# A change to a kernel

A Trainium2 kernel in raw Bass for eight cores. Each change is traced through the code before it is run; then its result is given, and at the end why.

## The inputs

From the reference program:

~~~python
kernel_name = 'mk_recurrent_d1_jaxref_2048_3717c6'
~~~

The reference program's inputs, by name, type and shape, before any split over the cores:

~~~text
L0_attn_x: float32 [4, 4096, 2048]
L0_attn_nu_log: float32 [256]
L0_attn_theta_log: float32 [256]
L0_attn_B_re: float32 [256, 2048]
L0_attn_B_im: float32 [256, 2048]
L0_attn_C_re: float32 [2048, 256]
L0_attn_C_im: float32 [2048, 256]
L0_attn_D: float32 [2048]
L0_ffn_w_router: float32 [2048]
L0_ffn_b_router: float32 []
L0_ffn_norm1_w: float32 [2048]
L0_ffn_wv: float32 [2048, 2048]
L0_ffn_bv: float32 [2048]
L0_ffn_wo: float32 [2048, 2048]
L0_ffn_norm2_w: float32 [2048]
L0_ffn_w_gate: float32 [2048, 5632]
L0_ffn_w_up: float32 [2048, 5632]
L0_ffn_w_down: float32 [5632, 2048]
~~~

## The kernel

This version passes the check below. Parts that the changes do not touch are left out, as marked.

~~~python
import numpy as np
import contextlib
import concourse.bass as bass
import concourse.mybir as mybir
from concourse.bass_utils import run_bass_kernel_spmd
F32 = mybir.dt.float32
BF16 = mybir.dt.bfloat16
U8 = mybir.dt.uint8
AL = mybir.AluOpType
AF = mybir.ActivationFunctionType
D = 2048
NK = 16
T = 2048
TS = 1024
NSUB = 2
FFC = 44
NG = 2
NR = 5
NWT = 32 + 2 * FFC + 3 * NK
L = 512
NCH = T // L
INV_D = float(np.float32(1.0 / D))
TWOPI = float(np.float32(2 * np.pi))
PI = float(np.pi)
C_NU, C_TH, C_MAG, C_COS, C_SIN = 0, 2, 4, 6, 8
C_S1, C_S2 = 10, 12
C_SW = 14
C_GR, C_GIM = 16, 18
C_BS = 20
C_T1, C_GAM = 24, 26
C_WR, C_WI = 28, 30
STARTS = [5, 8, 10, 12, 14, 16, 19, 21]
def stream_tile(w):
    if w < 64:
        return w % 32
    return 32 + (w - 64) % (NWT - 32)
def w_p3(s, e):
    return 32 * s + e
def w_p4(s, d):
    return 32 * s + NK + d
def w_p5(s, j):
    return 64 + (NWT - 32) * s + 2 * j
def w_p6(s, d):
    return 64 + (NWT - 32) * s + 2 * FFC + 3 * d
def unit_bank(u):
    return [0, 1, 2, 3, 6, 4, 5][u % 7] if u < 32 else (u - 32) % 6
def unit_ahead(u):
    return max(w for w in range(u) if unit_bank(w) == unit_bank(u))
DVE_CAST = [2, 5, 8, 11, 14]
NCA = NK - len(DVE_CAST)
def act_casts(k):
    return k + 1 - dve_casts(k)
def dve_casts(k):
    return len([t for t in DVE_CAST if t <= k])
def gu_pair(s, n):
    return n % 3 if s == 0 else (n + 2) % 4
def dn_bank(d):
    return 4 if d % 2 == 0 else 0
def xh_no(s, d):
    if s == 0:
        return d if d < 8 else None
    return None if 4 <= d < 10 else 8 + d if d < 4 else 2 + d
def hsq_no(s, d):
    return NK + NK * s + d
def st_tiles(e):
    return [] if e < 3 or e > 12 else [e - 3] if e < 7 else [2 * e - 10, 2 * e - 9]
NB_TILES = [0, 3, 3, 3, 4, 1, 2, 5, 3, 3, 5]
def nb_tiles(j):
    return range(sum(NB_TILES[:j]), sum(NB_TILES[:j + 1]))
R_START = 24
def u_units(c):
    return 2 * c
def build_nc():
    nc = bass.Bass("TRN2", target_bir_lowering=False)
    xT = nc.dram_tensor("xT", [D, T], F32, kind="ExternalInput")
    xNB = nc.dram_tensor("xNB", [D, T], F32, kind="ExternalInput")
    xTok = nc.dram_tensor("xTok", [TS, D], F32, kind="ExternalInput")
    xNBTok = nc.dram_tensor("xNBTok", [T, D], F32, kind="ExternalInput")
    wst = nc.dram_tensor("wst", [NWT, 128, 2048], F32, kind="ExternalInput")
    Bcat = nc.dram_tensor("Bcat", [128, NK * 512], F32, kind="ExternalInput")
    vparams = nc.dram_tensor("vparams", [128, 64], F32, kind="ExternalInput")
    router_w = nc.dram_tensor("router_w", [128, 16], F32, kind="ExternalInput")
    lru_in = nc.dram_tensor("lru_in", [128, 4], F32, kind="ExternalInput")
    brouter = nc.dram_tensor("brouter", [128, 1], F32, kind="ExternalInput")
    cmask = nc.dram_tensor("cmask", [128, 1], F32, kind="ExternalInput")
    out_d = nc.dram_tensor("out", [D, T], F32, kind="ExternalOutput")
    hsp = nc.dram_tensor("hspill", [D, T], F32)
    rowsp = nc.dram_tensor("rowspill", [3, TS], F32)
    nbrow = nc.dram_tensor("nbrow", [2 * NCH, L], F32)
    m_bc = nc.alloc_sbuf_tensor("m_bc", [128, T], F32)
    r_bc = nc.alloc_sbuf_tensor("r_bc", [128, T], F32)
    rr1_bc = nc.alloc_sbuf_tensor("rr1_bc", [128, T], F32)
    mask_bc = nc.alloc_sbuf_tensor("mask_bc", [128, T], U8)
    Hbf = nc.alloc_sbuf_tensor("Hbf", [128, 4 * T], BF16)
    vp = nc.alloc_sbuf_tensor("vp", [128, 64], F32)
    small = nc.alloc_sbuf_tensor("small", [128, 32], F32)
    ones_f = nc.alloc_sbuf_tensor("ones_f", [128, 128], F32)
    ones_bf = nc.alloc_sbuf_tensor("ones_bf", [128, 128], BF16)
    negones_bf = nc.alloc_sbuf_tensor("negones_bf", [128, 1], BF16)
    cmask_sb = nc.alloc_sbuf_tensor("cmask_sb", [128, 1], F32)
    br_sb = nc.alloc_sbuf_tensor("br_sb", [128, 1], F32)
    sw_sb = nc.alloc_sbuf_tensor("sw_sb", [128, 16], F32)
    tm = nc.alloc_sbuf_tensor("tm", [128, 80], F32)
    sw_t = nc.alloc_sbuf_tensor("sw_t", [128, 16], F32)
    arena = nc.alloc_sbuf_tensor("arena", [128, 164 * 256], F32)
    arena_bf = arena.ap().bitcast(BF16)
    def arF(off_kb, cols):
        return arena[:, off_kb * 256:off_kb * 256 + cols]
    def arB(off_kb, cols):
        return arena_bf[:, off_kb * 512:off_kb * 512 + cols]
    ps = [nc.alloc_psum_tensor("ps%d" % i, [128, 512], F32) for i in range(8)]
    x0 = [arF(4 * k, TS) for k in range(NK)]
    v_pl = [Hbf[:, e * TS:(e + 1) * TS] if e < 8 else arB(2 * e, TS) for e in range(NK)]
    h2_pl = [arB(32 + 2 * k, TS) for k in range(NK)]
    h1_pl = [arB(64 + 2 * k, TS) for k in range(NK)]
    ff_pl = [arB(2 * j if j < 16 else 96 + 2 * (j - 16) if j < 28 else 64 + 2 * (j - 28), TS)
             for j in range(FFC)]
    xl = [arF(o, TS) for o in (96, 100, 0, 4, 8, 12)]
    hr0 = [arF(104, TS), arF(108, TS)]
    accS = arF(104, TS)
    rowQ = arF(112, TS)
    xh = [arF(120 + 4 * i, TS) for i in range(4)]
    hsq = [arB(136, TS), arB(138, TS)]
    gx = [arF(136, 512), arF(138, 512)]
    t5 = [arF(140, 512), arF(142, 512)]
    ring = [arB(144 + 4 * i, 2048) for i in range(NR)]
    w1n = arB(109, 2 * NK)
    cpair, negc = tm[:, 16:18], tm[:, 0:NK]
    rms2 = [rr1_bc[:, s * TS:(s + 1) * TS] for s in range(NSUB)]
    hr1 = rr1_bc[:, 0:TS]
    tab = arF(112, 4 * L)
    Rre = [tab[:, 2 * g * L:(2 * g + 1) * L] for g in range(NG)]
    Rim = [tab[:, (2 * g + 1) * L:(2 * g + 2) * L] for g in range(NG)]
    tA, tB = arF(136, 256), arF(137, 256)
    bcat = arB(64, NK * 512)
    up_all = arF(80, 4 * L)
    upl = [up_all[:, i * L:(i + 1) * L] for i in range(4)]
    cpl = [arF(88 + 2 * i, L) for i in range(4)]
    pT = [rr1_bc[:, 0:L], rr1_bc[:, L:2 * L]]
    xc = [arB(120, NK * L), arB(96, NK * L)]
    nbt = [arF(24, 1024), arF(28, 1024)]
    nbst = arF(22, 12 * 32)
    nbtm = [tm[:, 8 * c:8 * c + 8] for c in range(NCH)]
    st1, mv1 = arF(104, 12 * NK), arF(108, 16)
    nbm, nbr = arF(136, L), arF(138, L)
    xc_buf = [0, 1, 0, 1, 0, 0, 0, 0]
    xc_use = [1, 1, 2, 2, 3, 4, 5, 6]
    es = contextlib.ExitStack()
    def sem(name):
        return es.enter_context(nc.semaphore(name))
    vp_in = sem("vp_in")
    small_in = sem("small_in")
    x0_in = [sem("x0_in%d" % i) for i in range(NK)]
    xl_in = [sem("xl_in%d" % i) for i in range(6)]
    rt_in = [sem("rt_in0"), sem("rt_in1")]
    xh_in = [sem("xh_in%d" % i) for i in range(4)]
    hr_in = [sem("hr_in0"), sem("hr_in1"), sem("hr_in2")]
    x6_in = [sem("x6_in0"), sem("x6_in1")]
    h6_in = [sem("h6_in0"), sem("h6_in1")]
# ... lines 160 to 189 left out
    rt_acc = sem("rt_acc")
    r_mm = sem("r_mm")
    mask_rdy = sem("mask_rdy")
    xl_sub = sem("xl_sub")
    h1_rdy = sem("h1_rdy")
    h1_dve = sem("h1_dve")
    p_mm = sem("p_mm")
    p_ev = sem("p_ev")
    v_rdy = sem("v_rdy")
    hsq_rdy = sem("hsq_rdy")
    hsq_mm = sem("hsq_mm")
    rms_dve = sem("rms_dve")
    rms_rdy = sem("rms_rdy")
    h2_tt = sem("h2_tt")
    h2_rdy = sem("h2_rdy")
    bs_mm = sem("bs_mm")
    bs_ev = sem("bs_ev")
    nbt_in = [sem("nbt_in0"), sem("nbt_in1")]
    nb_acc = sem("nb_acc")
    nrow_out = sem("nrow_out")
    nb_in = sem("nb_in")
    nb_free = sem("nb_free")
    u_mm = sem("u_mm")
    u_ev = sem("u_ev")
    nb_var = sem("nb_var")
    nb_root = sem("nb_root")
    h_made = sem("h_made")
    g_mm = sem("g_mm")
    up_mm = sem("up_mm")
    silu_rdy = sem("silu_rdy")
    ff_rdy = sem("ff_rdy")
    dn_mm = sem("dn_mm")
    ps_free = sem("ps_free")
    sel_rdy = sem("sel_rdy")
    g_rdy = sem("g_rdy")
    ep_done = sem("ep_done")
    def smc(c, w=1):
        return small[:, c:c + w]
    def o_tile(s, d):
        if xh_no(s, d) is None:
            return x0[d] if s == 0 else xl[(2 * NK + d - 4) % 6]
        return xh[xh_no(s, d) % 4]
    def spill_sem(s, d):
        if xh_no(s, d) is None:
            return (spilled_x0, 128) if s == 0 else (spilled_xl[d - 4], 16)
        return spilled[xh_no(s, d) % 4], 16 * (xh_no(s, d) // 4 + 1)
    def tensor(E):
        def weights(w):
            E.wait_ge(w_in[w % NR], 16 * (w // NR + 1))
            return ring[w % NR]
        def square_sum(n, bank, first, last):
            E.wait_ge(hsq_rdy, n + 1)
            for q in range(2):
                mm = E.matmul(ps[bank + q][:, :], ones_bf[:, :], hsq[n % 2][:, q * 512:(q + 1) * 512],
                              start=first, stop=last)
            mm.then_inc(hsq_mm, 1)
        def x_sum():
            E.wait_ge(acc_rdy, 1)
            for q in range(2):
                E.matmul(ps[6 + q][:, :], ones_f[:, :], accS[:, q * 512:(q + 1) * 512],
                         start=True, stop=True).then_inc(sm_mm, 1)
        def u_pair(c, pr):
            buf = xc[xc_buf[c]]
            E.wait_ge(u_ev, u_units(c) + pr)
            for i in range(2):
                for k in range(NK):
                    if i == 0 and k % 4 == 0:
                        E.wait_ge(xc_in[xc_buf[c]][k // 4], 16 * xc_use[c])
                    p = k * 512 + (pr + 2 * i) * 128
                    mm = E.matmul(ps[6 + i][:, :], bcat[:, p:p + 128], buf[:, k * L:(k + 1) * L],
                                  start=k == 0, stop=k == NK - 1)
            mm.then_inc(u_mm, 1)
        def b_sums():
            E.wait_ge(b_in, 16)
            for pl in range(4):
                for k in range(NK):
                    p = k * 512 + pl * 128
                    mm = E.matmul(ps[6][:, pl:pl + 1], bcat[:, p:p + 128], negones_bf[:, :],
                                  start=k == 0, stop=k == NK - 1)
            mm.then_inc(bs_mm, 1)
        def c_sum(e, wt):
            for k in range(NK):
                mm = E.matmul(ps[7][:, 2 * e:2 * e + 2], wt[:, k * 128:(k + 1) * 128], w1n[:, 2 * k:2 * k + 2],
                              start=k == 0, stop=k == NK - 1)
            mm.then_inc(c_mm, 1)
# ... lines 275 to 279 left out
        for k in range(NK):
# ... lines 281 to 284 left out
            for u in range(4):
                mm = E.matmul(ps[unit_bank(u)][:, :], first[u // 2][:, k * 128:(k + 1) * 128],
                              h1_pl[k][:, u % 2 * 512:(u % 2 + 1) * 512], start=k == 0, stop=k == NK - 1)
                if k == NK - 1:
                    mm.then_inc(p_mm, 1)
            square_sum(k, 4, k == 0, k == NK - 1)
        E.wait_ge(c_rd, 2)
        x_sum()
        for s in range(NSUB):
            for e in range(2 if s == 0 else 0, NK):
# ... lines 295 to 297 left out
                for q in range(2):
# ... lines 299 to 303 left out
                    for k in range(NK):
                        if s == 1 and e == 0 and q == 0:
                            E.wait_ge(h1_rdy, NCA + k + 1)
                        mm = E.matmul(ps[unit_bank(u)][:, :], wt[:, k * 128:(k + 1) * 128],
                                      h1_pl[k][:, q * 512:(q + 1) * 512], start=k == 0, stop=k == NK - 1)
                    mm.then_inc(p_mm, 1)
                    if s == 0 and q == 0:
                        if e >= 4:
# ... lines 312 to 315 left out
            for d in range(NK):
                wt = weights(w_p4(s, d))
                for q in range(2):
                    u = 64 * s + 32 + 2 * d + q
                    E.wait_ge(p_ev, unit_ahead(u) + 1)
                    for e in range(NK):
                        if d == 0:
                            E.wait_ge(v_rdy, 32 * s + 2 * e + q + 1)
                        mm = E.matmul(ps[unit_bank(u)][:, :], wt[:, e * 128:(e + 1) * 128],
                                      v_pl[e][:, q * 512:(q + 1) * 512], start=e == 0, stop=e == NK - 1)
                    mm.then_inc(p_mm, 1)
                if d >= 2:
                    if d == 2 and s == 0:
# ... lines 329 to 332 left out
        for s in range(NSUB):
            for j in range(FFC):
                wg = weights(w_p5(s, j))
                if j == 0:
                    E.wait_ge(h2_rdy, NK * (s + 1))
# ... lines 338 to 357 left out
                if s == 0 and j == 2:
                    E.wait_ge(rms_dve, 2)
                    b_sums()
                if s == 0 and j == STARTS[0]:
                    E.wait_ge(bs_ev, 1)
                if s == 0 and j - 1 in STARTS:
                    u_pair(STARTS.index(j - 1), 1)
                if s == 0 and j == R_START:
                    E.wait_ge(u_ev, u_units(2 * NCH))
                    E.wait_ge(w_sum, 1)
                    E.matmul(ps[6][:, 0:1], ones_f[:, :], sw_t[:, 0:1], start=True, stop=True).then_inc(s2_mm, 1)
                if s == 0 and j - R_START - NK in (0, 1):
# ... lines 370 to 375 left out
                    mm.then_inc(r_mm, 1)
                wu = weights(w_p5(s, j) + 1)
                for q in range(2):
                    bank = 2 * gu_pair(s, 2 * j + q) + 1
# ... lines 380 to 382 left out
                    mm.then_inc(up_mm, 1)
                if s == 0 and j in STARTS:
                    u_pair(STARTS.index(j), 0)
            for d in range(NK):
                b0 = dn_bank(d)
                for q in range(2):
# ... lines 389 to 394 left out
                    if s == 0 and d == 0:
                        E.wait_ge(u_ev, u_units(2 * NCH))
                    for t in range(3):
                        wd = weights(w_p6(s, d) + t)
# ... lines 399 to 413 left out
    def vector(E):
# ... lines 415 to 438 left out
        def mean_of_first():
            for q in range(2):
                cc = q * 512
                E.wait_ge(sm_mm, q + 1)
                mm = E.tensor_single_scalar(m_bc[:, cc:cc + 512], ps[6 + q][:, :], INV_D, AL.mult)
            mm.then_inc(m_rdy, 1)
            E.drain()
# ... lines 446 to 458 left out
        def scale_of_first():
            for q in range(2):
                cs = slice(q * 512, (q + 1) * 512)
                E.tensor_single_scalar(r_bc[:, cs], r_bc[:, cs], 1e-5, AL.add)
            E.drain()
            for q in range(2):
                cs = slice(q * 512, (q + 1) * 512)
                E.reciprocal(r_bc[:, cs], r_bc[:, cs]).then_inc(r_dve, 1)
        def c_read(e):
            E.wait_ge(c_mm, 2 if e < 2 else max(e + 1, 4))
            E.tensor_copy(cpair, ps[7][:, 2 * e:2 * e + 2]).then_inc(c_rd, 1)
            E.drain()
            E.tensor_tensor(negc[:, e:e + 1], cpair[:, 0:1], cpair[:, 1:2], AL.add)
            E.drain()
        var, t0, rv = tm[:, 24:32], tm[:, 32:40], tm[:, 48:56]
        rc, rc2 = tm[:, 56:64], tm[:, 64:72]
        def token_var():
            for i in range(8):
                E.bn_aggr(mv1[:, 2 * i:2 * i + 2], st1[:, 24 * i:24 * i + 24])
            E.drain()
            E.tensor_copy(tm[:, 72:80], mv1[:, 0:16:2])
            E.tensor_copy(var, mv1[:, 1:16:2])
            E.drain()
# ... lines 482 to 492 left out
        def router_acc(t):
            k, acc = t % NK, xh[2 + t // NK]
            E.wait_ge(rt_in[t % 2], 16 * (t // 2 + 1))
            if k == 0:
                E.tensor_single_scalar(acc, xh[t % 2], sw_sb[:, 0:1], AL.mult).then_inc(rt_acc, 1)
            else:
                E.scalar_tensor_tensor(acc, xh[t % 2], sw_sb[:, k:k + 1], acc, AL.mult, AL.add).then_inc(rt_acc, 1)
            E.drain()
        def router_mask(s):
            E.wait_ge(r_mm, s + 1)
            for q in range(2):
                cs = slice(s * TS + q * 512, s * TS + (q + 1) * 512)
                E.scalar_tensor_tensor(pT[q], m_bc[:, cs], smc(C_SW), ps[6 + q][:, :], AL.mult, AL.subtract)
            E.drain()
            for q in range(2):
                cs = slice(s * TS + q * 512, s * TS + (q + 1) * 512)
                E.tensor_tensor(pT[q], pT[q], r_bc[:, cs], AL.mult)
            E.drain()
            for q in range(2):
                cs = slice(s * TS + q * 512, s * TS + (q + 1) * 512)
                mm = E.tensor_single_scalar(mask_bc[:, cs], pT[q], br_sb[:, 0:1], AL.is_lt)
            mm.then_inc(mask_rdy, 1)
        def h1_sub(k):
            n = NK + k
            E.wait_ge(xl_in[n % 6], 16 * (n // 6 + 1))
            E.tensor_tensor(xl[n % 6], xl[n % 6], m_bc[:, TS:2 * TS], AL.subtract).then_inc(xl_sub, 1)
        def rms_of(s):
            E.wait_ge(hsq_mm, hsq_no(s, NK))
            for q in range(2):
                E.tensor_scalar(rms2[s][:, q * 512:(q + 1) * 512], ps[6 + q][:, :], INV_D, 1e-6, AL.mult, AL.add)
            E.drain()
            E.reciprocal(rms2[s][:, 0:512], rms2[s][:, 0:512])
            E.reciprocal(rms2[s][:, 512:1024], rms2[s][:, 512:1024])
            E.drain().then_inc(rms_dve, 1)
        def h2_scale(s, i):
            if s == 1:
                E.wait_ge(hr_in[2], 16 * (i + 1))
                E.tensor_tensor(hr1, hr1, rms2[1], AL.mult).then_inc(h2_tt, 1)
                return
            buf = hr0[i % 2]
            src = x0[NK - 1 - i] if i < 8 else buf
            if i >= 8:
                E.wait_ge(hr_in[i % 2], 16 * ((i - 8) // 2 + 1))
            elif i >= 2:
                E.wait_ge(h2_rdy, i - 1)
            E.tensor_tensor(buf, src, rms2[0], AL.mult).then_inc(h2_tt, 1)
        def table_level(t):
            g, n = t % 2, 2 << (t // 2)
# ... lines 541 to 571 left out
        re_one, im_one = slice(1, 4 * L, 2 * L), slice(L + 1, 4 * L, 2 * L)
        def chunk_turn():
            a, b, c, d = tab[:, re_end], tab[:, im_end], tab[:, re_one], tab[:, im_one]
            E.tensor_tensor(smc(C_WR, 2), a, c, AL.mult)
            E.tensor_tensor(smc(C_S1, 2), b, d, AL.mult)
            E.tensor_tensor(smc(C_WI, 2), a, d, AL.mult)
            E.tensor_tensor(smc(C_S2, 2), b, c, AL.mult)
            E.drain()
            E.tensor_tensor(smc(C_WR, 2), smc(C_WR, 2), smc(C_S1, 2), AL.subtract)
            E.tensor_tensor(smc(C_WI, 2), smc(C_WI, 2), smc(C_S2, 2), AL.add)
            E.drain()
            E.tensor_single_scalar(smc(C_WI, 2), smc(C_WI, 2), -1.0, AL.mult)
            E.drain()
        def token_sums(out, tile):
            E.bn_stats(out[:, 0:6], tile[:, 0:512])
            return E.bn_stats(out[:, 6:12], tile[:, 512:1024])
        def nb_var_of(c):
            E.drain()
            for i in range(4):
                E.bn_aggr(tm[:, 32 + 2 * i:34 + 2 * i], nbst[:, 96 * c + 24 * i:96 * c + 24 * i + 24])
            E.drain()
            E.tensor_copy(nbtm[c][:, 0:4], tm[:, 32:40:2])
            E.tensor_single_scalar(nbtm[c][:, 4:8], tm[:, 33:40:2], 1e-5, AL.add)
            E.drain()
            E.reciprocal(nbtm[c][:, 4:8], nbtm[c][:, 4:8])
            E.drain().then_inc(nb_var, 1)
        def u_out(c, g):
            E.wait_ge(u_mm, u_units(c) + g + 1)
            if c < NCH and g == 0:
                E.wait_ge(nb_in, 32 * (c + 1))
            cc = (c % NCH) * L
            mb, rb = (nbm, nbr) if c < NCH else (m_bc[:, cc:cc + L], r_bc[:, cc:cc + L])
            E.scalar_tensor_tensor(upl[2 * g], mb, smc(C_BS + 2 * g), ps[6][:, :], AL.mult, AL.add)
            E.scalar_tensor_tensor(upl[2 * g + 1], mb, smc(C_BS + 2 * g + 1), ps[7][:, :],
                                   AL.mult, AL.add).then_inc(u_ev, 1)
            E.drain()
            E.tensor_tensor(upl[2 * g], upl[2 * g], rb, AL.mult)
            mm = E.tensor_tensor(upl[2 * g + 1], upl[2 * g + 1], rb, AL.mult)
            if c < NCH and g == 1:
                mm.then_inc(nb_free, 1)
            E.drain()
        def turn(g):
            ur, ui, cr, ci = upl[2 * g], upl[2 * g + 1], cpl[2 * g], cpl[2 * g + 1]
            E.tensor_tensor(pT[0], ur, Rre[g], AL.mult)
            E.tensor_tensor(cr, ui, Rim[g], AL.mult)
            E.tensor_tensor(pT[1], ur, Rim[g], AL.mult)
            E.tensor_tensor(ci, ui, Rre[g], AL.mult)
            E.drain()
            E.tensor_tensor(cr, pT[0], cr, AL.subtract)
            E.tensor_tensor(ci, pT[1], ci, AL.add)
            E.drain()
        def scan(c):
# ... lines 624 to 626 left out
            E.drain()
            if c == 2 * NCH - 1:
                return
            gr, gi = up_all[:, re_end], up_all[:, im_end]
# ... lines 631 to 637 left out
            E.drain()
            if c == NCH - 1:
                E.tensor_single_scalar(smc(C_GR, 2), smc(C_GR, 2), cmask_sb[:, 0:1], AL.mult)
                E.tensor_single_scalar(smc(C_GIM, 2), smc(C_GIM, 2), cmask_sb[:, 0:1], AL.mult)
                E.drain()
        def turn_back(c, g):
            gr, gi = upl[2 * g], upl[2 * g + 1]
            cc = (c % NCH) * L
            hr = Hbf[:, 2 * g * T + cc:2 * g * T + cc + L]
            hi = Hbf[:, (2 * g + 1) * T + cc:(2 * g + 1) * T + cc + L]
# ... lines 648 to 676 left out
        for s in range(NSUB):
            c0 = s * TS
            for e in range(NK):
# ... lines 680 to 683 left out
                for q in range(2):
                    n = 32 * s + 2 * e + q
                    u = 64 * s + 2 * e + q
                    cc = c0 + q * 512
                    E.wait_ge(p_mm, u + 1)
                    if n >= 2:
                        E.wait_ge(v_rdy, n - 1)
# ... lines 691 to 700 left out
                if s == 0:
                    for t in st_tiles(e):
                        E.wait_ge(xl_in[t % 6], 16 * (t // 6 + 1))
                        token_sums(st1[:, 12 * t:12 * t + 12], xl[t % 6]).then_inc(st_acc, 1)
                    if e in (4, 6, 8, 10):
                        decay_part(e // 2 - 2)
# ... lines 707 to 719 left out
            for d in range(NK):
# ... lines 721 to 731 left out
                    E.wait_ge(xl_in[m % 6], 16 * (m // 6 + 1))
                E.tensor_tensor(xt, xt, m_bc[:, c0:c0 + TS], AL.subtract)
                E.drain()
                E.tensor_tensor(xt, xt, r_bc[:, c0:c0 + TS], AL.mult)
                E.drain()
                for q in range(2):
                    E.wait_ge(p_mm, u + q + 1)
                    E.tensor_tensor(xt[:, q * 512:(q + 1) * 512], xt[:, q * 512:(q + 1) * 512],
                                    ps[unit_bank(u + q)][:, :], AL.add).then_inc(p_ev, 1)
                if s == 0 and d >= 1:
                    h1_sub(d - 1)
                    if d == NK - 1:
                        h1_sub(d)
                if s == 1 and d < 4:
                    h2_scale(0, 12 + d)
                if s == 1 and d == 4:
                    chunk_turn()
        for s in range(NSUB):
            c0 = s * TS
            for j in range(FFC):
                if s == 0 and j == 0:
                    for d in range(4, 10):
                        E.wait_ge(*spill_sem(1, d))
                for q in range(2):
                    n = 2 * FFC * s + 2 * j + q
                    E.wait_ge(silu_rdy, n + 1)
                    E.wait_ge(up_mm, n + 1)
                    E.tensor_tensor(ff_pl[j][:, q * 512:(q + 1) * 512], t5[q],
                                    ps[2 * gu_pair(s, 2 * j + q) + 1][:, :], AL.mult).then_inc(ff_rdy, 1)
                    if s == 0 and q == 0 and j - 1 in STARTS:
                        turn(1)
                    if s == 0 and q == 0 and j - 2 in STARTS[NCH:]:
                        turn_back(STARTS.index(j - 2), 0)
                if s == 0 and j == 0:
                    rms_of(1)
                if s == 0 and j == 2:
# ... lines 768 to 770 left out
                    E.drain().then_inc(bs_ev, 1)
                if s == 0 and j - 1 in STARTS:
                    scan(STARTS.index(j - 1))
                if s == 0 and j - 2 in STARTS[NCH:]:
                    turn_back(STARTS.index(j - 2), 1)
                    if j - 2 == STARTS[-1]:
                        E.sem_inc(h_made, 1)
                if s == 0 and j == R_START - 1:
                    E.tensor_tensor(sw_t[:, 0:8], sw_sb[:, 0:8], sw_sb[:, 8:16], AL.add)
                    E.drain()
                    E.tensor_tensor(sw_t[:, 8:12], sw_t[:, 0:4], sw_t[:, 4:8], AL.add)
                    E.drain()
                    E.tensor_tensor(sw_t[:, 12:14], sw_t[:, 8:10], sw_t[:, 10:12], AL.add)
                    E.drain()
                    E.tensor_tensor(sw_t[:, 0:1], sw_t[:, 12:13], sw_t[:, 13:14], AL.add).then_inc(w_sum, 1)
                if s == 0 and j == R_START:
                    E.wait_ge(s2_mm, 1)
                    E.tensor_copy(smc(C_SW), ps[6][:, 0:1]).then_inc(mask_rdy, 1)
                if s == 0 and R_START <= j < R_START + NK:
                    router_acc(2 * (j - R_START))
                    router_acc(2 * (j - R_START) + 1)
                if s == 0 and j - R_START - NK in (0, 1):
                    router_mask(j - R_START - NK)
                for n in nb_tiles(j) if s == 0 else []:
                    E.wait_ge(nbt_in[n % 2], 16 * (n // 2 + 1))
                    token_sums(nbst[:, 12 * n:12 * n + 12], nbt[n % 2]).then_inc(nb_acc, 1)
                    if n % 8 == 7:
                        nb_var_of(n // 8)
                if s == 0 and j in STARTS:
                    u_out(STARTS.index(j), 0)
                    turn(0)
                    u_out(STARTS.index(j), 1)
            for d in range(NK):
                b0 = dn_bank(d)
                n = NK * s + d
                x6, h6 = xh[d % 2], xh[2 + d % 2]
                if s == 0 and d >= 1 and d <= 8:
                    if d == 1:
                        E.wait_ge(rms_rdy, 2)
                    h2_scale(1, 2 * (d - 1))
                E.wait_ge(x6_in[d % 2], 16 * (n // 2 + 1))
                E.wait_ge(h6_in[d % 2], 16 * (n // 2 + 1))
                for q in range(2):
                    cs = slice(q * 512, (q + 1) * 512)
                    cc = c0 + q * 512
# ... lines 816 to 836 left out
    def scalar(E):
        def decay_part(step):
            if step == 0:
                E.activation(smc(C_S1, 2), smc(C_NU, 2), AF.Abs)
                E.drain()
                E.activation(smc(C_S1, 2), smc(C_S1, 2), AF.Exp, bias=0.0, scale=-1.0)
                E.drain()
                E.activation(smc(C_S1, 2), smc(C_S1, 2), AF.Ln, bias=1.0, scale=1.0)
                E.copy(smc(C_S2, 2), smc(C_NU, 2))
                E.drain().then_inc(act_set, 1)
            elif step == 1:
                E.wait_ge(dve_set, 1)
                E.activation(smc(C_MAG, 2), smc(C_MAG, 2), AF.Exp, bias=0.0, scale=1.0)
                E.drain()
                E.activation(smc(C_MAG, 2), smc(C_MAG, 2), AF.Exp, bias=0.0, scale=-1.0).then_inc(act_set, 1)
                E.activation(smc(C_TH, 2), smc(C_TH, 2), AF.Exp, bias=0.0, scale=1.0)
                E.drain()
            elif step == 2:
                E.wait_ge(dve_set, 2)
                E.activation(smc(C_GAM, 2), smc(C_GAM, 2), AF.Sqrt, bias=0.0, scale=1.0).then_inc(act_set, 1)
                E.copy(smc(C_S1, 2), smc(C_TH, 2)).then_inc(act_set, 1)
            else:
                E.wait_ge(dve_set, 3)
                E.activation(smc(C_SIN, 2), smc(C_S1, 2), AF.Sin, bias=0.0, scale=1.0)
                E.activation(smc(C_S2, 2), smc(C_S1, 2), AF.Sin, bias=0.0, scale=0.5)
                E.drain().then_inc(act_set, 1)
        def square(n, src):
            if n >= 2:
                E.wait_ge(hsq_mm, n - 1)
            E.activation(hsq[n % 2], src, AF.Square, bias=0.0, scale=1.0).then_inc(hsq_rdy, 1)
        def rows_out(row, bank):
            E.copy(row[0:1, 0:512], ps[bank][0:1, :])
            E.copy(row[0:1, 512:1024], ps[bank + 1][0:1, :]).then_inc(row_cp, 1)
        def token_root():
            E.wait_ge(tm_var, 1)
            E.activation(tm[:, 56:72], tm[:, 56:72], AF.Sqrt, bias=0.0, scale=1.0).then_inc(tm_root, 1)
        def h1_scale(s, k):
            if s == 1:
                E.wait_ge(xl_sub, k + 1)
                E.wait_ge(p_mm, 32)
            E.activation(h1_pl[k], x0[k] if s == 0 else xl[(NK + k) % 6], AF.Identity, bias=0.0,
                         scale=vp[:, 16 + k:16 + k + 1]).then_inc(h1_rdy, 1)
        def nb_to_rows(c):
            E.wait_ge(nb_root, c + 1)
            for i in range(2):
                E.dma_start(out=nbrow[2 * c + i].rearrange("(p j) -> p j", j=4),
                            in_=nbtm[c][:, 4 * i:4 * i + 4]).then_inc(nrow_out, 16)
        def nb_to_all(c):
            E.wait_ge(nrow_out, 32 * (c + 1))
            if c == 0:
                E.wait_ge(hsq_mm, hsq_no(1, NK))
            else:
                E.wait_ge(nb_free, c)
            for i, to in enumerate((nbm, nbr)):
                E.dma_start(out=to, in_=nbrow[2 * c + i:2 * c + i + 1, :].broadcast_to([128, L])).then_inc(nb_in, 16)
        def hr_load(s, i):
            if s == 0:
                k = NK - 1 - i
                E.wait_ge(*spill_sem(0, k))
                E.wait_ge(h2_rdy, i - 1)
                E.dma_start(out=hr0[i % 2], in_=hsp[k * 128:(k + 1) * 128, 0:TS]).then_inc(hr_in[i % 2], 16)
            else:
                E.wait_ge(*spill_sem(1, i))
                E.wait_ge(h2_rdy, NK + i)
                E.dma_start(out=hr1, in_=hsp[i * 128:(i + 1) * 128, TS:2 * TS]).then_inc(hr_in[2], 16)
        def h2_cast(s, i):
            n = NK * s + i
            k = NK - 1 - i if s == 0 else i
            if s == 0 and i == 0:
                E.wait_ge(spilled_x0, 128)
            E.wait_ge(h2_tt, n + 1)
            E.activation(h2_pl[k], hr0[i % 2] if s == 0 else hr1, AF.Identity, bias=0.0,
                         scale=vp[:, 32 + k:32 + k + 1]).then_inc(h2_rdy, 1)
        E.wait_ge(vp_in, 16)
        for k in range(NK):
# ... lines 912 to 915 left out
        for q in range(2):
            cs = slice(q * 512, (q + 1) * 512)
            E.wait_ge(rr_dve, q + 1)
            E.activation(rr1_bc[:, cs], rr1_bc[:, cs], AF.Sqrt, bias=0.0, scale=1.0).then_inc(rr_rdy, 1)
        for s in range(NSUB):
            for e in range(NK):
                for q in range(2):
                    u = 64 * s + 2 * e + q
                    E.wait_ge(p_ev, u + 1)
                    E.activation(v_pl[e][:, q * 512:(q + 1) * 512], t5[q], AF.Identity,
                                 bias=vp[:, 48 + e:48 + e + 1], scale=1.0).then_inc(v_rdy, 1)
                if s == 0:
                    if e == 4:
# ... lines 929 to 933 left out
                    if e == 14:
                        for q in range(2):
                            cs = slice(q * 512, (q + 1) * 512)
                            E.wait_ge(r_dve, q + 1)
                            E.activation(r_bc[:, cs], r_bc[:, cs], AF.Sqrt, bias=0.0, scale=1.0).then_inc(r_rdy, 1)
                if s == 1 and e == 2:
                    E.wait_ge(rms_dve, 1)
                    E.activation(rms2[0], rms2[0], AF.Sqrt, bias=0.0, scale=1.0).then_inc(rms_rdy, 1)
                if s == 1 and e >= 4:
                    h2_cast(0, e - 4)
                    if e >= 10:
                        hr_load(0, e - 2)
            for d in range(NK):
                E.wait_ge(p_ev, 64 * s + 32 + 2 * d + 2)
                square(hsq_no(s, d), o_tile(s, d))
                if s == 0 and d >= 1:
                    h1_scale(1, d - 1)
                    if d == NK - 1:
                        h1_scale(1, d)
                if s == 1 and d < 4:
                    h2_cast(0, 12 + d)
                    if d < 2:
                        hr_load(0, 14 + d)
        for s in range(NSUB):
            for j in range(FFC):
                for q in range(2):
                    n = 2 * FFC * s + 2 * j + q
                    E.wait_ge(g_mm, n + 1)
                    if j >= 1:
                        E.wait_ge(ff_rdy, n - 1)
                    elif s == 1:
                        E.wait_ge(ep_done, 31 + q)
                    E.activation(t5[q], ps[2 * gu_pair(s, 2 * j + q)][:, :], AF.Silu, bias=0.0,
                                 scale=1.0).then_inc(silu_rdy, 1)
                if s == 0 and j == 0:
                    E.wait_ge(rms_dve, 2)
                    E.activation(rms2[1], rms2[1], AF.Sqrt, bias=0.0, scale=1.0).then_inc(rms_rdy, 1)
                if s == 0 and j in STARTS[:NCH]:
                    nb_to_all(STARTS.index(j))
                for n in nb_tiles(j) if s == 0 else []:
                    if n % 8 == 7:
                        rt = nbtm[n // 8][:, 4:8]
                        E.wait_ge(nb_var, n // 8 + 1)
                        E.activation(rt, rt, AF.Sqrt, bias=0.0, scale=1.0).then_inc(nb_root, 1)
                        nb_to_rows(n // 8)
            if s == 0:
                hr_load(1, 0)
            for d in range(NK):
                if s == 0 and d >= 1 and d <= 8:
                    h2_cast(1, 2 * (d - 1))
                    hr_load(1, 2 * (d - 1) + 1)
                for q in range(2):
                    E.wait_ge(sel_rdy, 32 * s + 2 * d + q + 1)
                    E.activation(gx[q], gx[q], AF.Silu, bias=0.0, scale=1.0).then_inc(g_rdy, 1)
                if s == 0 and d >= 1 and d <= 8:
                    h2_cast(1, 2 * (d - 1) + 1)
                    if d < 8:
                        hr_load(1, 2 * d)
    def sync(E):
        def rows_of(t, k, s):
            return t[k * 128:(k + 1) * 128, s * TS:(s + 1) * TS]
# ... lines 995 to 999 left out
            elif n >= 2:
                E.wait_ge(h1_rdy, act_casts(NK - 1))
                E.wait_ge(h1_dve, dve_casts(NK - 1))
                E.wait_ge(hsq_rdy, NK)
                E.wait_ge(acc_rdy, 1)
            if n < NK:
                src = xTok.ap().rearrange("(p j) d -> p j d", j=8)[:, n // 2, n % 2 * 1024:(n % 2 + 1) * 1024]
            else:
                src = rows_of(xT, n % NK if n < 2 * NK else n - 2 * NK + 4, 1)
            E.dma_start(out=xl[n % 6], in_=src).then_inc(xl_in[n % 6], 16)
        def xh_load(s, d):
            n = xh_no(s, d)
            if n >= 4:
                prev = [(t, k) for t in range(2) for k in range(NK) if xh_no(t, k) == n - 4][0]
                E.wait_ge(spilled[n % 4], 16 * (n // 4))
                E.wait_ge(hsq_rdy, hsq_no(*prev) + 1)
            E.dma_start(out=xh[n % 4], in_=rows_of(xT, d, s)).then_inc(xh_in[n % 4], 16)
        def to_rows():
            E.wait_ge(tm_root, 1)
            for i in range(3):
                E.dma_start(out=rowsp[i].rearrange("(p j) -> p j", j=8),
                            in_=tm[:, 56 + 8 * i:64 + 8 * i]).then_inc(row_out, 16)
            E.wait_ge(row_out, 48)
            E.dma_start(out=m_bc[:, TS:2 * TS], in_=rowsp[2:3, :].broadcast_to([128, TS])).then_inc(bc_in, 16)
            E.wait_ge(bc_in, 16)
            E.dma_start(out=rr1_bc[:, TS:2 * TS], in_=rowsp[1:2, :].broadcast_to([128, TS])).then_inc(bc_in, 16)
            E.dma_start(out=r_bc[:, TS:2 * TS], in_=rowsp[0:1, :].broadcast_to([128, TS])).then_inc(bc_in, 16)
        E.dma_start(out=vp[:, :], in_=vparams.ap()).then_inc(vp_in, 16)
        for k in range(NK):
            E.dma_start(out=x0[k], in_=rows_of(xT, k, 0)).then_inc(x0_in[k], 16)
        E.wait_ge(w_in[3], 16)
        for n in range(2):
            xl_load(n)
        E.dma_start(out=small[:, 0:4], in_=lru_in.ap()).then_inc(small_in, 16)
        E.dma_start(out=sw_sb[:, :], in_=router_w.ap()).then_inc(small_in, 16)
        E.dma_start(out=br_sb[:, :], in_=brouter.ap()).then_inc(small_in, 16)
        E.dma_start(out=cmask_sb[:, :], in_=cmask.ap()).then_inc(small_in, 16)
        E.wait_ge(w_in[4], 16)
        for n in range(2, NK + 6):
            xl_load(n)
            if 12 <= n < 15:
                xh_load(0, n - 12)
        to_rows()
        for s in range(NSUB):
            for d in range(NK):
                if s == 0 and d < 5:
                    xh_load(0, d + 3)
                elif s == 0 and d < 8:
                    xh_load(1, d - 5)
                elif s == 1 and d == 0:
                    xh_load(1, 3)
                elif s == 1 and (2 <= d < 6 or 11 <= d < 13):
                    xh_load(1, d + 8 if d < 6 else d + 3)
                if s == 1 or d < 8:
                    E.wait_ge(p_ev, 64 * s + 32 + 2 * d + 2)
                    E.dma_start(out=rows_of(hsp, d, s), in_=o_tile(s, d)).then_inc(spill_sem(s, d)[0], 16)
                if s == 0 and 1 <= d < NK - 5:
                    xl_load(NK + d + 5)
            if s == 0:
                E.wait_ge(p_ev, 64)
                for d in range(NK - 1, 7, -1):
                    E.dma_start(out=rows_of(hsp, d, s), in_=x0[d]).then_inc(spilled_x0, 16)
                for n in range(2 * NK, 2 * NK + 6):
                    xl_load(n)
        def x6_load(s, d):
            if NK * s + d >= 2:
                E.wait_ge(ep_done, 2 * (NK * s + d - 2) + 2)
            E.dma_start(out=xh[d % 2], in_=rows_of(xT, d, s)).then_inc(x6_in[d % 2], 16)
        def h6_load(s, d):
            n = NK * s + d
            if n >= 2:
                E.wait_ge(stored[d % 2], 16 * (n // 2))
            E.dma_start(out=xh[2 + d % 2], in_=rows_of(hsp, d, s)).then_inc(h6_in[d % 2], 16)
        E.wait_ge(p_mm, 128)
        for n in range(8 * NCH):
            if n >= 2:
                E.wait_ge(nb_acc, n - 1)
            E.dma_start(out=nbt[n % 2], in_=xNBTok[n // 8 * L:(n // 8 + 1) * L, :].rearrange(
                "(p j) d -> p j d", j=4)[:, n % 8 // 2, n % 2 * 1024:(n % 2 + 1) * 1024]).then_inc(nbt_in[n % 2], 16)
        E.wait_ge(u_mm, u_units(2 * NCH))
        for d in range(NK):
            E.wait_ge(*spill_sem(0, d))
            E.wait_ge(*spill_sem(1, d))
        for t in range(2 * NK):
            if t >= 2:
                E.wait_ge(rt_acc, t - 1)
            E.dma_start(out=xh[t % 2], in_=rows_of(xT, t % NK, t // NK)).then_inc(rt_in[t % 2], 16)
        E.wait_ge(rt_acc, 2 * NK)
        E.wait_ge(r_mm, 2)
        for n in range(2):
            x6_load(0, n)
            h6_load(0, n)
        for n in range(2 * NK):
            s, d = n // NK, n % NK
            E.wait_ge(ep_done, 2 * n + 2)
            E.dma_start(out=rows_of(out_d, d, s), in_=xh[2 + d % 2]).then_inc(stored[d % 2], 16)
# ... lines 1096 to 1100 left out
    def gpsimd(E):
        def b_load():
            E.wait_ge(p_mm, 96)
            E.dma_start(out=bcat, in_=Bcat.ap()).then_inc(b_in, 16)
        def chunk_load(c):
            buf = xc[xc_buf[c]].rearrange("p (k t) -> p k t", k=NK)
            src = (xNB if c < NCH else xT).ap().rearrange("(k p) t -> p k t", p=128)
            if c == 0:
                for d in range(12, 16):
                    E.wait_ge(*spill_sem(1, d))
                E.wait_ge(hsq_rdy, hsq_no(1, NK))
            elif c == 1:
                E.wait_ge(h2_rdy, NK)
                E.wait_ge(hsq_rdy, hsq_no(1, NK))
                for d in range(4, 10):
                    E.wait_ge(*spill_sem(1, d))
            elif c < 5:
                E.wait_ge(u_mm, u_units(c - 1))
            else:
                E.wait_ge(u_mm, u_units(c))
            cc = (c % NCH) * L
            for i in range(4):
                E.dma_start(out=buf[:, 4 * i:4 * i + 4, :],
                            in_=src[:, 4 * i:4 * i + 4, cc:cc + L]).then_inc(xc_in[xc_buf[c]][i], 16)
        for w in range(64 + 2 * (NWT - 32)):
            if 2 <= w < NR:
                E.wait_ge(x0_in[[7, 11, 14][w - 2]], 16)
            if w >= NR:
                used = w - NR
                i = (used - 64) % (NWT - 32)
                s = (used - 64) // (NWT - 32)
                if used < 64:
                    E.wait_ge(p_mm, 2 * used + 2)
                elif i < 2 * FFC:
                    E.wait_ge(up_mm if i % 2 else g_mm, 2 * (FFC * s + i // 2) + 2)
                else:
                    d, t = (i - 2 * FFC) // 3, (i - 2 * FFC) % 3
                    E.wait_ge(dn_mm, 6 * (NK * s + d) + 3 + t + 1)
                if used == w_p4(1, 14):
                    b_load()
                if used == w_p5(0, 1):
                    chunk_load(0)
                if used == w_p5(0, 4):
                    chunk_load(1)
                for c in range(2, 2 * NCH):
                    if used == w_p5(0, STARTS[c - 2 if c < 5 else c - 1] + 1) + 1:
                        chunk_load(c)
            E.dma_start(out=ring[w % NR], in_=wst[stream_tile(w)]).then_inc(w_in[w % NR], 16)
    with nc.Block() as block:
        block.tensor(tensor)
        block.vector(vector)
        block.scalar(scalar)
        block.sync(sync)
        block.gpsimd(gpsimd)
    es.close()
    return nc
_CACHE = {}
def _pack_inputs(inputs):
    f32 = np.float32
    x = np.asarray(inputs["L0_attn_x"], f32)
# ... lines 1161 to 1181 left out
    def col16(v):
        return np.ascontiguousarray(np.asarray(v, f32).reshape(NK, 128).T)
# ... lines 1184 to 1196 left out
    for c in range(8):
# ... lines 1198 to 1202 left out
        m.update(xT=xs, xNB=xnb, cmask=cm,
                 xTok=np.ascontiguousarray(x[b, half * T + TS:(half + 1) * T, :]),
                 xNBTok=np.ascontiguousarray(x[b, 0:T, :]))
        in_maps.append(m)
    return in_maps
def kernel(**inputs):
    in_maps = _pack_inputs(inputs)
    if "nc" not in _CACHE:
        _CACHE["nc"] = build_nc()
    nc = _CACHE["nc"]
    res = run_bass_kernel_spmd(nc, in_maps, core_ids=list(range(8)))
    out = np.empty((4, 4096, D), np.float32)
    for c in range(8):
        b, half = c // 2, c % 2
        out[b, half * T:(half + 1) * T, :] = res.results[c]["out"].T
    return out
~~~

## The check

Each version is built for the chip and then run in the instruction-level simulator with its race detector on. The run must end, and the outputs must be finite and agree with the reference within bounds. A version can fail by a data race, a semaphore race, a deadlock, NaN or inf, wrong values, a read of memory that it has not written, or a refusal by the build. The simulator fills memory that was never written with NaN and refuses most reads of bytes that still belong to an earlier tile.

## Change 1, to the kernel above

~~~diff
--- before.py
+++ after.py
@@ -29,7 +29,7 @@
 C_BS = 20
 C_T1, C_GAM = 24, 26
 C_WR, C_WI = 28, 30
-STARTS = [5, 8, 10, 12, 14, 16, 19, 21]
+STARTS = [4, 7, 10, 12, 14, 16, 19, 21]
 def stream_tile(w):
     if w < 64:
         return w % 32
@@ -64,9 +64,11 @@
     return NK + NK * s + d
 def st_tiles(e):
     return [] if e < 3 or e > 12 else [e - 3] if e < 7 else [2 * e - 10, 2 * e - 9]
-NB_TILES = [0, 3, 3, 3, 4, 1, 2, 5, 3, 3, 5]
+NBO = 10
+def nbo_tiles(d):
+    return [d - 2] if 2 <= d < 2 + NBO else []
 def nb_tiles(j):
-    return range(sum(NB_TILES[:j]), sum(NB_TILES[:j + 1]))
+    return [NBO + 2 * j, NBO + 2 * j + 1] if j <= 10 else []
 R_START = 24
 def u_units(c):
     return 2 * c
@@ -138,8 +140,8 @@
     cpl = [arF(88 + 2 * i, L) for i in range(4)]
     pT = [rr1_bc[:, 0:L], rr1_bc[:, L:2 * L]]
     xc = [arB(120, NK * L), arB(96, NK * L)]
-    nbt = [arF(24, 1024), arF(28, 1024)]
-    nbst = arF(22, 12 * 32)
+    nbt = [arF(80 + 4 * i, 1024) for i in range(4)] + [arF(24, 1024), arF(28, 1024)]
+    nbst = tm[:, 40:64]
     nbtm = [tm[:, 8 * c:8 * c + 8] for c in range(NCH)]
     st1, mv1 = arF(104, 12 * NK), arF(108, 16)
     nbm, nbr = arF(136, L), arF(138, L)
@@ -204,9 +206,9 @@
     h2_rdy = sem("h2_rdy")
     bs_mm = sem("bs_mm")
     bs_ev = sem("bs_ev")
-    nbt_in = [sem("nbt_in0"), sem("nbt_in1")]
+    nbt_in = [sem("nbt_in%d" % i) for i in range(6)]
     nb_acc = sem("nb_acc")
-    nrow_out = sem("nrow_out")
+    nrow_out = [sem("nrow_out%d" % c) for c in range(NCH)]
     nb_in = sem("nb_in")
     nb_free = sem("nb_free")
     u_mm = sem("u_mm")
@@ -223,6 +225,8 @@
     sel_rdy = sem("sel_rdy")
     g_rdy = sem("g_rdy")
     ep_done = sem("ep_done")
+    def nbt_no(n):
+        return (n % 4, n // 4 + 1) if n < NBO else (4 + n % 2, (n - NBO) // 2 + 1)
     def smc(c, w=1):
         return small[:, c:c + w]
     def o_tile(s, d):
@@ -586,15 +590,22 @@
             E.bn_stats(out[:, 0:6], tile[:, 0:512])
             return E.bn_stats(out[:, 6:12], tile[:, 512:1024])
         def nb_var_of(c):
-            E.drain()
-            for i in range(4):
-                E.bn_aggr(tm[:, 32 + 2 * i:34 + 2 * i], nbst[:, 96 * c + 24 * i:96 * c + 24 * i + 24])
-            E.drain()
             E.tensor_copy(nbtm[c][:, 0:4], tm[:, 32:40:2])
             E.tensor_single_scalar(nbtm[c][:, 4:8], tm[:, 33:40:2], 1e-5, AL.add)
             E.drain()
             E.reciprocal(nbtm[c][:, 4:8], nbtm[c][:, 4:8])
             E.drain().then_inc(nb_var, 1)
+        def nb_sums(n):
+            buf, use = nbt_no(n)
+            E.wait_ge(nbt_in[buf], 16 * use)
+            token_sums(nbst[:, 12 * (n % 2):12 * (n % 2) + 12], nbt[buf]).then_inc(nb_acc, 1)
+            if n % 2 == 1:
+                i = n % 8 // 2
+                E.drain()
+                E.bn_aggr(tm[:, 32 + 2 * i:34 + 2 * i], nbst)
+                E.drain()
+            if n % 8 == 7:
+                nb_var_of(n // 8)
         def u_out(c, g):
             E.wait_ge(u_mm, u_units(c) + g + 1)
             if c < NCH and g == 0:
@@ -746,6 +757,8 @@
                     h2_scale(0, 12 + d)
                 if s == 1 and d == 4:
                     chunk_turn()
+                for n in nbo_tiles(d) if s == 1 else []:
+                    nb_sums(n)
         for s in range(NSUB):
             c0 = s * TS
             for j in range(FFC):
@@ -792,10 +805,7 @@
                 if s == 0 and j - R_START - NK in (0, 1):
                     router_mask(j - R_START - NK)
                 for n in nb_tiles(j) if s == 0 else []:
-                    E.wait_ge(nbt_in[n % 2], 16 * (n // 2 + 1))
-                    token_sums(nbst[:, 12 * n:12 * n + 12], nbt[n % 2]).then_inc(nb_acc, 1)
-                    if n % 8 == 7:
-                        nb_var_of(n // 8)
+                    nb_sums(n)
                 if s == 0 and j in STARTS:
                     u_out(STARTS.index(j), 0)
                     turn(0)
@@ -877,12 +887,15 @@
             E.activation(h1_pl[k], x0[k] if s == 0 else xl[(NK + k) % 6], AF.Identity, bias=0.0,
                          scale=vp[:, 16 + k:16 + k + 1]).then_inc(h1_rdy, 1)
         def nb_to_rows(c):
+            rt = nbtm[c][:, 4:8]
+            E.wait_ge(nb_var, c + 1)
+            E.activation(rt, rt, AF.Sqrt, bias=0.0, scale=1.0).then_inc(nb_root, 1)
             E.wait_ge(nb_root, c + 1)
             for i in range(2):
                 E.dma_start(out=nbrow[2 * c + i].rearrange("(p j) -> p j", j=4),
-                            in_=nbtm[c][:, 4 * i:4 * i + 4]).then_inc(nrow_out, 16)
+                            in_=nbtm[c][:, 4 * i:4 * i + 4]).then_inc(nrow_out[c], 16)
         def nb_to_all(c):
-            E.wait_ge(nrow_out, 32 * (c + 1))
+            E.wait_ge(nrow_out[c], 32)
             if c == 0:
                 E.wait_ge(hsq_mm, hsq_no(1, NK))
             else:
@@ -954,6 +967,9 @@
                     h2_cast(0, 12 + d)
                     if d < 2:
                         hr_load(0, 14 + d)
+                for n in nbo_tiles(d) if s == 1 else []:
+                    if n % 8 == 7:
+                        nb_to_rows(n // 8)
         for s in range(NSUB):
             for j in range(FFC):
                 for q in range(2):
@@ -972,9 +988,6 @@
                     nb_to_all(STARTS.index(j))
                 for n in nb_tiles(j) if s == 0 else []:
                     if n % 8 == 7:
-                        rt = nbtm[n // 8][:, 4:8]
-                        E.wait_ge(nb_var, n // 8 + 1)
-                        E.activation(rt, rt, AF.Sqrt, bias=0.0, scale=1.0).then_inc(nb_root, 1)
                         nb_to_rows(n // 8)
             if s == 0:
                 hr_load(1, 0)
@@ -1014,6 +1027,12 @@
                 E.wait_ge(spilled[n % 4], 16 * (n // 4))
                 E.wait_ge(hsq_rdy, hsq_no(*prev) + 1)
             E.dma_start(out=xh[n % 4], in_=rows_of(xT, d, s)).then_inc(xh_in[n % 4], 16)
+        def nb_load(n):
+            buf, use = nbt_no(n)
+            if use > 1:
+                E.wait_ge(nb_acc, n - 3 if n < NBO else n - 1)
+            E.dma_start(out=nbt[buf], in_=xNBTok[n // 8 * L:(n // 8 + 1) * L, :].rearrange(
+                "(p j) d -> p j d", j=4)[:, n % 8 // 2, n % 2 * 1024:(n % 2 + 1) * 1024]).then_inc(nbt_in[buf], 16)
         def to_rows():
             E.wait_ge(tm_root, 1)
             for i in range(3):
@@ -1050,6 +1069,10 @@
                     xh_load(1, 3)
                 elif s == 1 and (2 <= d < 6 or 11 <= d < 13):
                     xh_load(1, d + 8 if d < 6 else d + 3)
+                if s == 1 and d == 0:
+                    E.wait_ge(p_mm, 96)
+                if s == 1 and d < NBO:
+                    nb_load(d)
                 if s == 1 or d < 8:
                     E.wait_ge(p_ev, 64 * s + 32 + 2 * d + 2)
                     E.dma_start(out=rows_of(hsp, d, s), in_=o_tile(s, d)).then_inc(spill_sem(s, d)[0], 16)
@@ -1071,11 +1094,8 @@
                 E.wait_ge(stored[d % 2], 16 * (n // 2))
             E.dma_start(out=xh[2 + d % 2], in_=rows_of(hsp, d, s)).then_inc(h6_in[d % 2], 16)
         E.wait_ge(p_mm, 128)
-        for n in range(8 * NCH):
-            if n >= 2:
-                E.wait_ge(nb_acc, n - 1)
-            E.dma_start(out=nbt[n % 2], in_=xNBTok[n // 8 * L:(n // 8 + 1) * L, :].rearrange(
-                "(p j) d -> p j d", j=4)[:, n % 8 // 2, n % 2 * 1024:(n % 2 + 1) * 1024]).then_inc(nbt_in[n % 2], 16)
+        for n in range(NBO, 8 * NCH):
+            nb_load(n)
         E.wait_ge(u_mm, u_units(2 * NCH))
         for d in range(NK):
             E.wait_ge(*spill_sem(0, d))
@@ -1138,9 +1158,9 @@
                     E.wait_ge(dn_mm, 6 * (NK * s + d) + 3 + t + 1)
                 if used == w_p4(1, 14):
                     b_load()
-                if used == w_p5(0, 1):
+                if used == w_p5(0, 0):
                     chunk_load(0)
-                if used == w_p5(0, 4):
+                if used == w_p5(0, 3):
                     chunk_load(1)
                 for c in range(2, 2 * NCH):
                     if used == w_p5(0, STARTS[c - 2 if c < 5 else c - 1] + 1) + 1:
~~~

### Trace

**Step 1. The diff, hunk by hunk.**
- `STARTS`: the first two chunk starts move from 5, 8 to 4, 7.
- `NB_TILES` is replaced by `NBO = 10`, `nbo_tiles(d)` (tile d-2 for d = 2..11) and `nb_tiles(j)` (tiles 10+2j and 11+2j for j ≤ 10).
- `nbt` becomes six buffers: KB 80, 84, 88, 92, then 24, 28. `nbst` moves to `tm[:, 40:64]`.
- `nbt_in` becomes six semaphores, `nrow_out` one per chunk; `nbt_no` maps a tile to (buffer, use).
- vector: `nb_var_of` loses its `bn_aggr` part, `nb_sums` is new, and it is called in the s = 1 down-projection loop and at j.
- scalar: the Sqrt moves into `nb_to_rows`, which is also called in the s = 1 d loop; `nb_to_all` waits `nrow_out[c]`.
- sync: `nb_load` is new, ten loads go into the d loop after `p_mm` 96, and the rest stay after `p_mm` 128.
- gpsimd: `chunk_load(0)` and `chunk_load(1)` come one j earlier.

**Step 2. Tile counts.** d = 2..11 gives tiles 0..9. j = 0 gives 10, 11; j = 6 gives 22, 23; j = 10 gives 30, 31. That is 32 tiles, each once and in order. The tile's DRAM index expression is unchanged.

**Step 3. Do nbt[0..3] overwrite live bytes at KB 80..96?** These bytes are `h1_pl[8..15]`, later `up_all` (80..88) and `cpl` (88..96). `h1_pl` is last read by PE in the s = 1 first projection, units 64..95. Each unit increments `p_mm` on its last matmul, and matmuls complete in program order, so 96 means all those reads are done. Sync has `E.wait_ge(p_mm, 96)` at s = 1, d = 0, before `nb_load(0)`. `bcat` ends at KB 80. `upl` is first written by DVE at j = 4, after tile 9's sums on the same engine and after tile 9's DMA was waited for. No overlap in time.

**Step 4. nbt[4], nbt[5] at KB 24..32.** These hold `v_pl[12..15]` until `p_mm` 128, a wait that stays ahead of `for n in range(NBO, 8 * NCH)`. The next writer is `ff_pl[12]` at j = 12, while the last tiles are read at j = 10. Closed by both ends.

**Step 5. Buffer reuse and semaphore values.** n = 4: buffer 0, use 2, waits `nb_acc` 1, so tile 0 is consumed. n = 9: buffer 1, use 3, waits 6, so tile 5 is consumed. n = 10 and 11: use 1, no wait needed beyond `p_mm`. n = 12: buffer 4, use 2, waits 11, so tile 10 is consumed. n = 31: buffer 5, use 11, waits 30, so tile 29 is consumed. DVE has passed the earlier `nbt_in` wait before the next DMA on that semaphore starts, so no two in-flight DMAs share a count. The Trainium skill's DMA page asks for one semaphore per in-flight slot, and this holds.

**Step 6. Is `tm[:, 40:64]` still in use?** `rv` is 48:56, `rc` 56:64, and `to_rows` reads 56:80 by DMA. `to_rows` waits `row_out` 48 on sync before the d loops; tile 0's load follows on sync, and DVE writes `nbst` only after `nbt_in[0]`. ACT's `token_root` is ordered through `tm_root` by the same chain. `nbtm[0]`, 0:8, overlaps `negc`; its first write is at s = 1, d = 9, after all evacuations of the first projection on DVE. Columns 32:40 hold `bn_aggr` results; `t0` belongs to `token_var`. Parts of `token_var` and the evacuation are left out, but they precede on DVE. No conflict appears in the printed lines.

**Step 7. Are the small statistics ordered within DVE?** Even n writes 40:52, odd n writes 52:64; then `E.drain()`, `bn_aggr(tm[:, 32 + 2 * i:...], nbst)`, `E.drain()`. Operand widths are the old ones, 24 in and 2 out. The next even tile writes after the drain. At n = 7, i = 3, so all four pairs are present when `nb_var_of(0)` copies 32:40 and 33:40. Its removed leading drain is supplied by `nb_sums`. Before n = 9's aggregate writes 34.., no, n = 9 has i = 0 and writes 32:34; the reads in `nb_var_of` have been drained by then too.

**Step 8. Deadlock in the s = 1 d loop?** Sync at d = 4 needs `nb_acc` 1, from DVE at d = 2. That needs xh number 10 (loaded during s = 0) and tile 0 (sync d = 0). Sync at d = 9 needs `nb_acc` 6, from DVE d = 7, whose operand is an `xl` buffer loaded before this loop. DVE d = 10 needs xh 12, issued at sync d = 2, ahead of that trip's `nb_load`. DVE d = 14 needs xh 16, issued at sync d = 11, where no nb wait remains. The `p_mm` 96 wait precedes a spill wait of `p_ev` 98, so it needs nothing later than itself.

**Step 9. ACT at d = 9.** After `square`, `nb_to_rows(0)` waits `nb_var` 1, made by DVE at d = 9 after its `p_ev`. That needs tile 7, issued at sync d = 7 on `nb_acc` 4. PE at d = 9 uses squares already issued. No cycle. The Sqrt result is waited on through `nb_root` before the DMAs.

**Step 10. Can the rows of chunk 1 satisfy chunk 0's wait?** Rows of chunk 1 are now issued at j = 2, before `nb_to_all(0)` at j = 4. `nrow_out[c]` is separate, gets exactly 32, and is waited at 32. `nb_in` stays serial: the next pair waits `nb_free` c.

**Step 11. Are the chunk rows ready at the starts?** Chunk 0 (tile 7) is ready before j = 0. Chunk 1 (tile 15) at j = 2, start 7. Chunk 2 (tile 23) at j = 6, start 10. Chunk 3 (tile 31) at j = 10, start 12. At j = 10 ACT runs `nb_to_all(2)`, needing `nb_free` 2 from DVE j = 7, before it waits `nb_var` 4; DVE does tiles 30, 31 before `u_out(2, 0)`. No circular wait. `nb_to_all(0)` still waits `hsq_mm` 48 before writing KB 136..140.

**Step 12. STARTS[0] = 4 against the biases.** `b_sums` is at j = 2 and DVE signals `bs_ev` at j = 2. PE waits for it at j = 4, before `u_pair(0, 0)` touches banks 6 and 7. `rms_dve` 2 precedes `b_sums`, so `rms_of(1)` has read those banks. `pT` at j = 4 overwrites `rms2[0]`, last used by `h2_scale(0, 15)` on DVE at s = 1, d = 3.

**Step 13. Earlier chunk loads.** `chunk_load(0)` at `g_mm` 2 writes KB 120..136, the `xh` buffers; it waits spills 12..15 (buffers 2, 3, 0, 1, all final uses) and `hsq_rdy` 48. `chunk_load(1)` writes KB 96..112 and waits spills 4..9, `h2_rdy` 16 and `hsq_rdy` 48, covering `xl[0]`, `xl[1]` and `hr0`. Chunk 2 loads at j = 5's up tile, after `u_mm` 2; chunk 3 at j = 8's, after `u_mm` 4. PE issues `u_pair(c, 1)` before that up matmul, so gpsimd is not blocked for ever.

**Step 14. Weighing.** No fault remains. The riskiest new access is the DMA into KB 80..96 during the s = 1 projection, and `E.wait_ge(p_mm, 96)` closes it; next is `tm[:, 40:64]`, closed by `row_out` 48. The residual doubt lies in the omitted lines. The forecast is that the version passes.

Verdict before the run: it passes the check (chance of passing: 88 in 100).

### Result

The version passed the check.

## Why change 1 passed

A near version failed with a semaphore race:

~~~text
SemaphoreRace: Activation (I-16600) waits for semaphore $211 nrow_out >= 32, which can be met by Activation (I-16545) (incremented it to 16), Activation (I-16546) (incremented it to 32) and also by Activation (I-16586) (incremented it to 48), Activation (I-16587) (incremented it to 64): on hardware the wait may pass after either.
~~~

From that version to this one:

~~~diff
--- before.py
+++ after.py
@@ -209,5 +209,5 @@
     nbt_in = [sem("nbt_in%d" % i) for i in range(6)]
     nb_acc = sem("nb_acc")
-    nrow_out = sem("nrow_out")
+    nrow_out = [sem("nrow_out%d" % c) for c in range(NCH)]
     nb_in = sem("nb_in")
     nb_free = sem("nb_free")
@@ -894,7 +894,7 @@
             for i in range(2):
                 E.dma_start(out=nbrow[2 * c + i].rearrange("(p j) -> p j", j=4),
-                            in_=nbtm[c][:, 4 * i:4 * i + 4]).then_inc(nrow_out, 16)
+                            in_=nbtm[c][:, 4 * i:4 * i + 4]).then_inc(nrow_out[c], 16)
         def nb_to_all(c):
-            E.wait_ge(nrow_out, 32 * (c + 1))
+            E.wait_ge(nrow_out[c], 32)
             if c == 0:
                 E.wait_ge(hsq_mm, hsq_no(1, NK))
~~~

The place most open to a break is the row counter of the neighbour statistics. On ACT, `nb_to_rows(0)` now runs at d = 9 of the s = 1 loop. `nb_to_rows(1)` follows at j = 2, when tile 15 is done, and only then does `nb_to_all(0)` wait at j = 4.

With one `nrow_out`, chunk 1's two DMAs can be in flight at the wait for 32. The message says this: counts 16 and 32 come from I-16545 and I-16546, likely chunk 0's rows, and 48 and 64 from I-16586 and I-16587, likely chunk 1's. The rule is in the message and on the Trainium skill's DMA page: DMAs in flight on one semaphore fill each other's counts, and same-engine DMAs complete in no fixed order.

Now `nrow_out[c]` gets 16 + 16 from its own chunk, and `E.wait_ge(nrow_out[c], 32)` needs both.

The kernel before the change was protected by order on ACT: `nb_to_all(0)` at j = 5 came before chunk 1's rows at j = 6, `nb_to_all(1)` before chunk 2's rows at j = 8, and `nb_to_all(2)` before chunk 3's at j = 10. Without the split, chunk 1's wait at j = 7 would also follow chunk 2's rows at j = 6 (not run).

On a chip. No chip run of this version is shown, and a pass in the simulator leaves that open.

The trace in hindsight. The forecast was right. Step 10 decided it: it places chunk 1's rows at j = 2, before the wait at j = 4, and closes with the separate `nrow_out[c]` at 32, which is what the near version's message confirms. Step 14 names KB 80..96 as riskiest instead; `E.wait_ge(p_mm, 96)` does close that. A label in step 1 is off: its "down-projection loop" is the d loop that waits for `p_mm`, not the later one of `dn_mm`. The recounts agree: 10 + 22 tiles, `nb_acc` 1, 6, 11 and 30, `p_ev` 98, `hsq_mm` 48. Steps 6, 9 and 12 lean partly on left-out lines (`token_var`, the evacuation, where PE waits for squares, the bias read). The pass settles those doubts for the simulator only.

To carry over. When producers of a shared DMA counter are moved earlier, check whether the next group's DMAs are now issued before the previous group's wait, with nothing ordering them after the previous group's completions; if so, the cumulative count no longer identifies the group: give each group in flight its own semaphore, or issue the next group only after the previous group's wait, as the kernel before the change did.
